# A change to a kernel

A Trainium2 kernel in raw Bass. Each change is traced through the code before it is run; then its result is given, and at the end why.

## The inputs

The reference program's inputs, by name, type and shape:

~~~text
x: float32 [8, 1024, 512]
cond_1024: float32 [8, 512]
L0_cond_Wqkv: float32 [512, 1536]
L0_cond_bqkv: float32 [1536]
L0_cond_Wproj: float32 [512, 512]
L0_cond_bproj: float32 [512]
L0_cond_W1: float32 [512, 2048]
L0_cond_b1: float32 [2048]
L0_cond_W2: float32 [2048, 512]
L0_cond_b2: float32 [512]
L0_cond_Wt: float32 [512, 3072]
L0_cond_bt: float32 [3072]
L0_cond_g1: float32 [512]
L0_cond_be1: float32 [512]
L0_cond_g2: float32 [512]
L0_cond_be2: float32 [512]
L1_cond_w_proj: float32 [1024, 512]
L1_cond_b_proj: float32 [1024]
L1_cond_rms_weight: float32 [512]
~~~

## The kernel

This version passes the check below. Parts that the changes do not touch are left out, as marked.

~~~python
# ... lines 1 to 3 stand in the diff
from concourse import mybir
def build_block(nc, t, out):
    fp32 = mybir.dt.float32
    fp32r = mybir.dt.float32r
    ALU = mybir.AluOpType
    ACT = mybir.ActivationFunctionType
    AX = mybir.AxisListType
    B, L, D = t["x"].shape
    P = 128
    H, HD = 16, 32
# ... lines 14 to 16 left out
    CH = 512
    NCH = L // CH
    TT = CH // P
    NG = H * HD // P
    GH = P // HD
    KT = L // P
    LN_EPS, RMS_EPS, Q_EPS = 1e-5, 1e-6, 1e-5
    SCALE = float(HD) ** -0.5
    ROUND = 12582912.0
    NC = B * NCH
    RAW = 3 * D // 2
    WR = t["w_projT"].shape[1] // P
    BT, GAMMA, BETA, BQK, B1 = 0, (24, 32), (28, 36), 40, 48
    GATE1, GATE1_BIAS, GATE2, GATE2_BIAS, RMS_SCALE, RMS_SHIFT = range(6)
    PARTS = 3 * HD
    ROWS = PARTS + 2
    NU = B * NG * NCH
# ... lines 34 to 54 stand in the diff
        def sem(name):
            return whole.enter_context(nc.semaphore(name))
        def sems(name, n):
            return [sem(f"{name}{i}") for i in range(n)]
        ALIGN, COARSE = 32, 512
        holes = [[-(-nc.sbuf_base // ALIGN) * ALIGN, nc.sbuf_top // ALIGN * ALIGN]]
        class Region:
            def __init__(self, top=False):
                self.spans, self.top = [], top
            def __call__(self, name, shape, dt=fp32, coarse=False):
# ... lines 65 to 73 left out
                if self.top:
                    self.spans.append((at, hole[1]))
                    hole[1] = at
                else:
                    self.spans.append((hole[0], at + size))
                    hole[0] = at + size
                return nc.alloc_sbuf_tensor_at(name, shape, dt, offset=at)
            def close(self):
                cuts = sorted([list(x) for x in self.spans] + [x for x in holes if x[0] < x[1]])
                holes[:] = []
                for lo, hi in cuts:
                    if holes and holes[-1][1] == lo:
                        holes[-1][1] = hi
                    else:
                        holes.append([lo, hi])
        keep = Region()
        ident = keep("ident", [P, P], coarse=True)
        ones = keep("ones", [P, HD])
# ... lines 92 to 120 left out
        siluT = s0("siluT", [P, KD, HD])
# ... lines 122 to 132 left out
        cqT = sq("cqT", [P, KD, HD])
# ... lines 134 to 138 left out
        early = Region(top=True)
        wproj_region = Region(top=True)
        k_stack = [early("k_stack0", [ROWS, GH, L], fp32r)]
        q_stack = [None, early("q_stack1", [ROWS, GH, CH], fp32r)]
        v_group = [early("v_group0", [P, KT, P], coarse=True)]
        q_stack[0] = early("q_stack0", [ROWS, GH, CH], fp32r)
        max_part = early("max_part", [P, N_MAX])
        max_q = early("max_q", [P, GH * TT])
        negmax_hi = early("negmax_hi", [GH * TT, P], fp32r)
        negmax_lo = early("negmax_lo", [GH * TT, P], fp32r)
        probs_own = [early("probs0", [P, GH, CH], coarse=True)]
# ... lines 150 to 154 left out
        k_stack.append(s2("k_stack1", [ROWS, GH, L], fp32r))
        q_stack.append(s2("q_stack2", [ROWS, GH, CH], fp32r))
        probs_own += [s2(f"probs{kt}", [P, GH, CH], coarse=True) for kt in range(1, KT - ROTATING)]
        probs_round = [s2(f"probs_round{i}", [P, GH, CH], coarse=True) for i in range(ROTATING)]
        v_group.append(s2("v_group1", [P, KT, P], coarse=True))
        attn = [s2("attn_other", [P, NG, L]), project_region("attn_last", [P, NG, L])]
        attn_hi = [project_region(f"attn_hi{i}", [P, NG, P], fp32r) for i in range(2)]
        attn_lo = [project_region(f"attn_lo{i}", [P, NG, P], fp32r) for i in range(2)]
# ... lines 163 to 165 left out
        den_inv = project_region("den_inv", [P, CH // HD])
# ... lines 167 to 170 left out
        early.close()
# ... lines 172 to 177 left out
        def piece_buffers(count):
            for n in range(len(w1_hi), len(w1_hi) + count):
                w1_hi.append(s3(f"w1_hi{n}", [P, KD, HB * P], fp32r))
                w1_lo.append(s3(f"w1_lo{n}", [P, KD, HB * P], fp32r))
                w2_hi.append(s3(f"w2_hi{n}", [P, HB, D], fp32r))
                w2_lo.append(s3(f"w2_lo{n}", [P, HB, D], fp32r))
# ... lines 184 to 195 left out
        x1.append(s3("x1_1", [P, TT, D]))
# ... lines 197 to 199 left out
        psum = whole.enter_context(nc.psum_tensor("psum", [P, 8, 512], fp32))
# ... lines 201 to 217 left out
        pe_proj1, act_qk, dve_evict1 = sem("pe_proj1"), sem("act_qk"), sem("dve_evict1")
# ... lines 219 to 225 left out
                                            sem("a_cq"), sem("a_out_bias"))
        a_wproj = sem("a_wproj")
        pe_smax, dve_smax, dve_gather = sem("pe_smax"), sem("dve_smax"), sem("dve_gather")
        dve_neghi = sem("dve_neghi")
        pe_st, act_exp, pe_pv, act_weighted = (sem("pe_st"), sem("act_exp"), sem("pe_pv"),
                                               sem("act_weighted"))
        pe_merged = sem("pe_merged")
        pool_sum, pe_den, dve_turned, dve_recip, dve_spread, dve_attn = (
            sem("pool_sum"), sem("pe_den"), sem("dve_turned"), sem("dve_recip"),
# ... lines 235 to 240 stand in the diff
        a_wr, act_w12, pool_w12 = sems("a_wr", 3), sem("act_w12"), sem("pool_w12")
        a_x1, a_g1b, a_r3, a_y = sems("a_x1", 2), sem("a_gate1_bias"), sem("a_rows3"), sems("a_y", 2)
        a_gr, pool_x1 = sem("a_gated_read"), sem("pool_x1")
        dve_norm2, act_sqrt2, dve_xn2 = sem("dve_norm2"), sem("act_sqrt2"), sem("dve_xn2")
        pe_tr2, dve_full2, act_h2, dve_lo2 = (sem("pe_tr2"), sem("dve_full2"), sem("act_h2"),
                                              sem("dve_lo2"))
        pe_up, act_g, act_ghi, dve_glo, pe_down = (sem("pe_up"), sem("act_g"), sem("act_ghi"),
                                                   sem("dve_glo"), sem("pe_down"))
# ... lines 249 to 273 left out
        def wp_piece(r):
            k, part = divmod(r, WR // KD)
# ... lines 276 to 280 left out
        POOL_STEPS = [(what, POOL_ORDER[i - 1:i] == "-") for i, what in enumerate(POOL_ORDER)
# ... lines 282 to 284 left out
        MERGED = [to for _, to in PAIRS.values()]
        LAST_SUMS = [kt for kt in SUMS if kt not in MERGED]
        def sums_done(u, kt):
            return len(SUMS) * u + (LAST_SUMS if u == NU - 2 else SUMS).index(kt) + 1
        def sp_stage1(sp):
# ... lines 290 to 314 left out
            for c in range(NC):
                b, half = divmod(c, NCH)
                for j in range(2 * KD):
                    n = c * 2 * KD + j
                    sp.wait_ge(act_qk, n + 1)
                    sp.wait_ge(dve_evict1, c * 12 + j + 1)
# ... lines 321 to 350 left out
                for i in range(TT):
                    n = c * TT + i
                    at = half * CH + i * P
                    sp.wait_ge(dve_evict1, c * 12 + 8 + i + 1)
# ... lines 355 to 364 left out
        def load_xT_part(sp, c, k):
            b, half = divmod(c, NCH)
# ... lines 367 to 369 left out
        def load_x_part(sp, c, i):
            b, half = divmod(c, NCH)
# ... lines 372 to 383 left out
        def x_chunk(c):
            b, half = divmod(c, NCH)
# ... lines 386 to 434 left out
        def load_keys(sp, G, parts=(0, 1, 2)):
            b, g = divmod(G, NG)
            at = D + g * P
            for n in parts:
                part = n % 2
                sp.dma_start(
                    k_stack[G % 2][n * HD:(n + 1) * HD, :, :].bitcast(fp32),
                    qk_dram[b, part, at:at + P, :].rearrange("(h d) t -> d h t", h=GH)
                ).then_inc(a_k[G % 2], 16)
        def load_values(sp, G):
            b, g = divmod(G, NG)
# ... lines 446 to 448 left out
        def load_q(sp, u):
            G, h = divmod(u, NCH)
            b, g = divmod(G, NG)
            for n, part in enumerate((0, 0, 1)):
                sp.dma_start(
                    q_stack[u % 3][n * HD:(n + 1) * HD, :, :].bitcast(fp32),
                    qk_dram[b, part, g * P:(g + 1) * P, h * CH:(h + 1) * CH]
                    .rearrange("(h d) t -> d h t", h=GH)).then_inc(a_q[u % 3], 16)
        def send_max(sp, u):
            sp.wait_ge(dve_neghi, u + 1)
            sp.wait_ge(dve_smax, ring_of_send(u) + 1)
            if u >= 3:
                sp.wait_ge(pe_st, (u - 2) * 32)
            for n, m in enumerate((negmax_hi, negmax_lo)):
                sp.dma_start(q_stack[u % 3][PARTS + n:PARTS + n + 1, :, :].bitcast(fp32),
                             m[:, :].bitcast(fp32)).then_inc(a_m[u % 3], 16)
        def ring_of_send(u):
            if u == 0:
                return N_MAX
            return N_MAX * (u + 1) + u
# ... lines 469 to 477 left out
        def pe_norm_rows(pe, half, n):
            if half == 0:
                pe.wait_ge(act_silu, 1)
                pe.wait_ge(a_wt[(0, 2)[n]], 16)
                bank = MM[2 + n]
            else:
# ... lines 484 to 488 left out
                bank = SIDE
            for k in range(KD):
                i = pe.matmul(psum[k * HD:(k + 1) * HD, bank, :], siluT[:, k, :],
# ... lines 492 to 512 left out
        def pe_side_work(pe, step):
# ... lines 514 to 518 left out
            elif k in (2, 3):
# ... lines 520 to 522 left out
                for kk in range(KD):
                    i = pe.matmul(psum[kk * HD:(kk + 1) * HD, (SIDE, TR[0])[half], :], siluT[:, kk, :],
# ... lines 525 to 538 left out
                i.then_inc(pe_side, 1)
            elif k == 43:
                for n in range(2):
                    if n == 0:
                        pe.wait_ge(side_free, 6)
                    for kk in range(KD):
                        i = pe.matmul(psum[kk * HD:(kk + 1) * HD, (SIDE, TR[0])[n], :], cqT[:, kk, :],
                                      wp[:, kk, n * D:(n + 1) * D], start=True, stop=True)
                    i.then_inc(pe_side, 1)
# ... lines 548 to 553 stand in the diff
                return
            at.n += 1
            G = u // NCH
            h, rest = divmod(n, TT * NCH)
            i, kh = divmod(rest, NCH)
# ... lines 559 to 574 stand in the diff
            for n in range(2):
                pe_norm_rows(pe, 0, n)
            pe.wait_ge(pool_const, 2)
            pe_norm_vectors(pe, 0)
            for f in range(KD):
                pe_features(pe, f)
            def early():
                if at.n < N_MAX + LEAD:
                    pe_maximum(pe, at)
            pe_first_products(pe)
            for c in range(NC):
                hi, lo = hT[c % 2]
                last = c == NC - 1
                for j in range(3 * KD):
# ... lines 589 to 592 left out
                    if n >= len(MM):
                        pe.wait_ge(dve_evict1, n - len(MM) + 1)
# ... lines 595 to 605 left out
                        if last and j == 2 * KD:
                            pe_send_max(pe, at, 0)
                        cut = slice((j - 2 * KD) * P, (j - 2 * KD + 1) * P)
                        terms = [(hi[:, k, cut], lo[:, k, cut], wqkv_hi[:, k, 2 * D:3 * D],
                                  wqkv_lo[:, k, 2 * D:3 * D]) for k in range(KD)]
                    if last and 1 <= j <= KD:
                        early()
                    if n >= len(MM):
                        three_pass(pe, psum[:, bank1(n), :], terms,
                                   early if last and j else None).then_inc(pe_proj1, 1)
                    if j < 2 * KD:
                        pe_side_work(pe, side_step(c, j))
        def pe_first_products(pe):
            hi, lo = hT[0]
            pe.wait_ge(act_rows, 2)
            for k in range(KD):
                pe.wait_ge(act_feat, k + 1)
                pe.wait_ge(dve_lo, k + 1)
                pe.wait_ge(act_wsplit, k + 1)
                pe.wait_ge(pool_wsplit, k + 1)
                for j in range(len(MM)):
                    cut = slice(j * P, (j + 1) * P)
                    left, right, out = wqkv_hi[:, k, cut], hi[:, k, :], psum[:, bank1(j), :]
# ... lines 629 to 633 left out
        def act_stage1(act):
# ... lines 635 to 647 left out
            for c in range(NC):
                last = c == NC - 1
                if last:
                    act.wait_ge(a_wproj, 16)
                    act.wait_ge(side_free, 8)
                    act.activation(wproj_hi[:, :, :], probs_own[0][:, :, :],
                                   ACT.Copy).then_inc(act_wprojhi, 1)
# ... lines 655 to 672 left out
            act.activation(exp_probe[:, :], ones[:, 0:1], ACT.Exp)
# ... lines 674 to 679 left out
        def act_norm_rows(act, half, n):
# ... lines 681 to 683 left out
            act.activation(ln_rows[:, n, :], psum[:, SIDE if half else MM[2 + n], :],
                           ACT.Copy).then_inc(act_rows, 1)
        def act_split_wqkv(act, n, k):
            act.wait_ge(a_wraw[k], 16 * (n + 1))
            act.activation(wqkv_hi[:, k, n * RAW:(n + 1) * RAW], wqkv_raw[k][:, :],
                           ACT.Copy).then_inc(act_wsplit, 1)
# ... lines 690 to 721 left out
        def dve_normalise(dve):
            dve.wait_ge(act_sqrt1, 1)
            for i in range(TT):
                s = dve.tensor_scalar(xn[:, i, :], x_in[:, i, :], moments[:, i, 0:1],
                                      inv_std[:, i:i + 1], ALU.subtract, ALU.mult)
# ... lines 727 to 758 left out
        def dve_feature(dve, c, f):
# ... lines 760 to 772 left out
            if c:
                dve.tensor_tensor(h_full[n % 2][:, :], xT_bufs[c % 2][:, f, :], spread[:, 0:CH],
                                  ALU.subtract).then_inc(dve_centred, 1)
# ... lines 776 to 782 left out
        def dve_feature_lo(dve, c, f):
# ... lines 784 to 788 left out
            dve.scalar_tensor_tensor(hT[c % 2][1][:, f, :], h_full[n % 2][:, :],
                                     ln_shift[:, 0, f, b:b + 1],
                                     hT[c % 2][0][:, f, :].bitcast(fp32), ALU.add,
                                     ALU.subtract).then_inc(dve_lo, 1)
        def dve_fold_rows(dve, out, bias, n, bank=SIDE):
            for k in range(KD):
                if k:
                    dve.wait_ge(dve_part, n * (KD - 1) + k)
                i = dve.tensor_tensor(out, psum[k * HD:k * HD + B, bank, :], out if k else bias,
                                      ALU.add)
                i.then_inc(dve_part if k < KD - 1 else side_free, 1)
        def dve_side_work(dve, step):
# ... lines 801 to 835 left out
            elif k is not None and 12 <= k < 12 + 3 * WR:
                r, part = divmod(k - 12, 3)
                o, i = wq_tmp[r % 2], wp_piece(r)
                n = 12 + 5 * r
                if part == 0:
# ... lines 841 to 844 left out
                    dve.tensor_scalar(o[:, :], o[:, :], ROUND, -1.0, ALU.subtract,
# ... lines 846 to 850 left out
                else:
                    dve.wait_ge(dve_side, n + 3)
                    dve.tensor_tensor(o[:, :], o[:, :], i, ALU.subtract).then_inc(dve_side, 1)
                    dve.wait_ge(dve_side, n + 4)
                    dve.tensor_tensor(i, i, o[:, :], ALU.add).then_inc(dve_side, 1)
            elif k == 36:
# ... lines 857 to 873 left out
                dve.tensor_scalar(cq_tmp[:, :], cq_tmp[:, :], ROUND, -128.0, ALU.subtract,
# ... lines 875 to 879 left out
                dve.tensor_tensor(cq_tmp[:, :], cq_tmp[:, :], cq[:, :],
                                  ALU.subtract).then_inc(dve_side, 1)
# ... lines 882 to 896 left out
                dve.wait_ge(side_free, 8)
                dve.scalar_tensor_tensor(emb[:, 0, :], emb[:, 0, :], 1.0, out_bias[:, 2, :],
                                         ALU.add, ALU.mult).then_inc(dve_rows, 3)
        def dve_maximum(dve, at):
            u, n = divmod(at.n, N_MAX)
            if u >= NU:
                return
            at.n += 1
# ... lines 905 to 911 stand in the diff
                dve.wait_ge(dve_smax, at.turn)
                if u:
                    dve.wait_ge(pe_smax, ring_of_send(u - 1) + 1)
                dve.tensor_reduce(max_q[:, :],
                                  max_part[:, :].rearrange("p (n k) -> p n k", k=NCH), axis=AX.X,
                                  op=ALU.max).then_inc(dve_gather, 1)
        def dve_send_max(dve, at, u):
# ... lines 919 to 925 stand in the diff
            dve.scalar_tensor_tensor(negmax_lo[:, :], psum[0:GH * TT, bank, 0:P], -1.0,
                                     negmax_hi[:, :].bitcast(fp32), ALU.mult,
                                     ALU.subtract).then_inc(dve_smax, 1)
            at.turn += 1
        def dve_stage1(dve, at):
            dve.wait_ge(pool_const, 2)
            dve.tensor_reduce(fold[:, :], ident[:, :].rearrange("p (k b) -> p b k", b=HD)[:, 0:B, :],
                              axis=AX.X, op=ALU.add).then_inc(dve_fold, 1)
# ... lines 934 to 944 left out
            def early(count):
                for _ in range(count):
                    if at.n < N_MAX + LEAD:
                        dve_maximum(dve, at)
            for c in range(NC):
                last = c == NC - 1
                for j in range(2 * KD):
                    n = c * 2 * KD + j
                    if last and j:
                        early(KD + 1 if j <= KD else KD)
# ... lines 955 to 958 left out
                    dve.scalar_tensor_tensor(o[:, 1, :], psum[:, bank1(c * 12 + j), :],
                                             cols[:, BQK + j:BQK + j + 1],
                                             o[:, 0, :].bitcast(fp32), ALU.add,
                                             ALU.subtract).then_inc(dve_evict1, 1)
# ... lines 963 to 970 left out
                for i in range(TT):
                    n = c * TT + i
                    if last:
                        early(KD)
                    dve.wait_ge(pe_proj1, c * 12 + 8 + i + 1)
                    if n == 0:
                        dve.wait_ge(a_bv, 16)
                    if n >= 3:
                        dve.wait_ge(a_v[n % 3], 16 * (n // 3))
                    dve.tensor_tensor(v_out[n % 3][:, :], psum[:, bank1(c * 12 + 8 + i), :],
                                      bv[:, :], ALU.add).then_inc(dve_evict1, 1)
        def pool_stage1(pool):
            pool.memset(ident[:, :], 0.0).then_inc(pool_const, 1)
            pool.wait_ge(pool_const, 1)
            pool.affine_select(out=ident[:, :], in_=ident[:, :], compare_op=ALU.not_equal,
                               fill=1.0, base=0, pattern=[[-1, P]],
                               channel_multiplier=1).then_inc(pool_const, 1)
            pool.memset(siluT[:, :, :], 0.0).then_inc(pool_pad, 1)
            pool.memset(ones[:, :], 1.0).then_inc(pool_const, 1)
            for n in range(2):
                for k in range(KD):
                    pool.wait_ge(act_wsplit, n * KD + k + 1)
                    cut = slice(n * RAW, (n + 1) * RAW)
                    pool.tensor_tensor(wqkv_lo[:, k, cut], wqkv_raw[k][:, :],
                                       wqkv_hi[:, k, cut].bitcast(fp32),
                                       ALU.subtract).then_inc(pool_wsplit, 1)
# ... lines 997 to 1004 left out
            pool.memset(k_stack[0][PARTS:ROWS, :, :].bitcast(fp32), 1.0).then_inc(pool_ones, 1)
# ... lines 1006 to 1008 left out
            pool.tensor_tensor(wproj_lo[:, :, :], probs_own[0][:, :, :],
                               wproj_hi[:, :, :].bitcast(fp32),
                               ALU.subtract).then_inc(pool_wprojlo, 1)
        def sp_attention(sp):
# ... lines 1013 to 1017 left out
            for u in range(NU - 1):
                G, half = divmod(u, NCH)
                b = u // PER_B
                tile = u - PROJ_LAG
# ... lines 1022 to 1028 left out
                if u % PER_B == 2 and b:
                    if b >= 2:
                        sp.wait_ge(dve_gated, 8 * (b - 1))
                    load_gates(sp, b)
                values = 0
                for what in ORDER:
# ... lines 1035 to 1049 left out
        def store_gated(sp, n):
            b, i = divmod(n, KT)
            sp.wait_ge(dve_gated, n + 1)
            sp.dma_start(gated_dram[b, i * P:(i + 1) * P, :],
                         gated[n % 2][:, :]).then_inc(a_gated[n % 2], 16)
        def pe_score(pe, u, kt, h):
            G = u // NCH
            n = (u * KT + kt) * GH + h
# ... lines 1058 to 1062 left out
            else:
                pe.wait_ge(dve_evict1, NC * 12 - 4 + n)
            pe.matmul(psum[:, ST[n % 3], :], k_stack[G % 2][0:ROWS, h, kt * P:(kt + 1) * P],
                      q_stack[u % 3][0:ROWS, h, :], start=True, stop=True).then_inc(pe_st, 1)
        def pe_values(pe, u, kt):
            G = u // NCH
            pe.wait_ge(act_exp, (u * KT + kt + 1) * GH)
            if kt == 0:
                pe.wait_ge(a_vg[G % 2], 16 * (G // 2 + 1))
                if u:
                    pe.wait_ge(act_weighted, u)
                else:
                    pe.wait_ge(dve_evict1, NC * 12)
            for h in range(GH):
                i = pe.matmul(psum[h * HD:(h + 1) * HD, PV_BANK, :],
                              v_group[G % 2][:, kt, h * HD:(h + 1) * HD],
# ... lines 1079 to 1098 stand in the diff
            left, right = ((hi, wproj_hi), (hi, wproj_lo), (lo, wproj_hi))[kind]
            i = pe.matmul(psum[:, bank, :], left[:, k, :], right[:, k, :], start=m == 0,
                          stop=m == 3 * KD - 1)
            if m == 3 * KD - 1:
                i.then_inc(pe_proj2, 1)
        def pe_project(pe, n, bank):
            for m in range(3 * KD):
                pe_project_product(pe, n, bank, m)
        def pe_attention(pe, at):
            for u in range(NU - 1):
                scores, values, products = 0, 0, 0
                for what in ORDER:
                    if what == "s":
                        pe_score(pe, u, *divmod(scores, GH))
                        scores += 1
                    elif what == "m":
                        pe_maximum(pe, at)
                    elif what == "!":
                        pe_send_max(pe, at, u + 1)
                    elif what == "V":
                        if values >= PV_LAG:
                            pe_values(pe, u, values - PV_LAG)
                        elif u:
                            pe_values(pe, u - 1, values - PV_LAG + KT)
                        values += 1
# ... lines 1124 to 1132 stand in the diff
            if b < B - 1:
                act.wait_ge(dve_attn, PER_B * (b + 1))
            else:
                act.wait_ge(dve_attn, NU - 1 if i < KT // 2 else NU)
            if n >= 2:
# ... lines 1138 to 1143 stand in the diff
                act.wait_ge(dve_attn, u - 1)
            act.activation(weighted[u % 2][:, :], psum[:, PV_BANK, :],
                           ACT.Copy).then_inc(act_weighted, 1)
        def act_wait_for_stage1(act, kt):
            if kt == 0:
                act.wait_ge(pool_wprojlo, 1)
            elif kt == 1:
                act.wait_ge(pe_proj1, NC * 12)
            elif kt == 4:
                act.wait_ge(dve_evict1, NC * 12)
# ... lines 1154 to 1156 left out
        def act_wait_for_buffer(act, u, kt):
# ... lines 1158 to 1164 left out
            else:
                act.wait_ge(pe_pv, KT * (u - 1) + kt + 1)
                if kt % 2 and u == NU - 1:
                    act.wait_ge(pe_merged, MERGED.index(kt) + 1)
# ... lines 1169 to 1172 left out
        def act_exponential(act, u, kt, h):
# ... lines 1174 to 1177 left out
            n = (u * KT + kt) * GH + h
            act.wait_ge(pe_st, n + 1)
            act.activation(probs(u, kt)[:, h, :], psum[:, ST[n % 3], :],
                           ACT.Exp, scale=SCALE).then_inc(act_exp, 1)
        def act_attention(act):
            for u in range(NU - 1):
                tile = u - PROJ_LAG
                scores = 0
                for what in ORDER:
                    if what == "s":
                        act_exponential(act, u, *divmod(scores, GH))
                        scores += 1
                    elif what == "w" and u:
# ... lines 1191 to 1200 stand in the diff
                dve.wait_ge(dve_evict1, NC * 12)
                for i in range(3):
                    dve.wait_ge(a_qk[i], 16 * ((NC * 8 + 2 - i) // 3))
                    dve.wait_ge(a_v[i], 16 * ((NC * 4 + 2 - i) // 3))
            dve.wait_ge(pe_den, u + 1)
            if u:
                dve.wait_ge(dve_recip, u)
            dve.transpose(den_turned[:, :], psum[:, den_bank(u), :]).then_inc(dve_turned, 1)
        def dve_recip_columns(dve, u):
# ... lines 1210 to 1212 left out
            dve.reciprocal(den_inv[:, :], den_turned[:, :].rearrange("p (n q) -> p n q", q=HD)
                           [:, :, 0]).then_inc(dve_recip, 1)
        def dve_spread_columns(dve, u):
            dve.wait_ge(dve_recip, u + 1)
            dve.transpose(psum[:, den_bank(u), :].rearrange("p (n q) -> p n q", q=HD),
                          den_inv[:, :].unsqueeze(2).to_broadcast([P, CH // HD, HD])
                          ).then_inc(dve_spread, 1)
        def dve_normalise_attention(dve, u):
            G, half = divmod(u, NCH)
            b, g = divmod(G, NG)
            dve.wait_ge(dve_spread, u + 1)
# ... lines 1224 to 1230 stand in the diff
            b = n // KT
            dve.wait_ge(pe_proj2, n + 1)
            if n % KT == 0:
                dve.wait_ge(a_g[b % 2], 16 * (b // 2 + 1))
            if n >= 2:
# ... lines 1236 to 1241 stand in the diff
                    if what == "m":
                        dve_maximum(dve, at)
# ... lines 1244 to 1250 stand in the diff
                        dve_recip_columns(dve, u - 1)
                    elif what == "p" and u:
# ... lines 1253 to 1263 stand in the diff
        def pool_pair(pool, u, which):
            of, to = PAIRS[which]
            pool.wait_ge(act_exp, (u * KT + to + 1) * GH)
            pool.wait_ge(pe_pv, KT * u + to + 1)
            pool.dma_start(out=probs(u, to)[:, :, :], in_=probs(u, of)[:, :, :],
                           accum_op=ALU.add).then_inc(a_pair[which], 16)
        def pool_add(pool, u, kt):
            total = probs(u, KT - ROTATING)
            first = kt == SUMS[0]
            if first:
                pool.wait_ge(act_exp, (u * KT + KT - ROTATING + 1) * GH)
# ... lines 1275 to 1279 left out
            else:
                pool.wait_ge(act_exp, (u * KT + kt + 1) * GH)
            pool.tensor_tensor(total[:, :, :], total[:, :, :], probs(u, kt)[:, :, :],
                               ALU.add).then_inc(pool_sum, 1)
        def pool_attention(pool):
# ... lines 1285 to 1287 left out
            pool.memset(k_stack[1][PARTS:ROWS, :, :].bitcast(fp32), 1.0).then_inc(pool_ones, 1)
            pool.wait_ge(pe_proj1, NC * 12)
            pool.wait_ge(dve_evict1, NC * 12)
            for i in range(3):
                pool.wait_ge(a_qk[i], 16 * ((NC * 8 + 2 - i) // 3))
                pool.wait_ge(a_v[i], 16 * ((NC * 4 + 2 - i) // 3))
            pool.wait_ge(pool_ones, 2)
            for u in range(NU - 1):
                for what, before in POOL_STEPS:
                    v = u - before
                    if v < 0:
# ... lines 1299 to 1314 stand in the diff
            at = n * HB
            if which == 0:
                return (raw[:, :].rearrange("p (a b) -> p a b", a=KD),
                        t["W1"].rearrange("(k p) m -> p k m", p=P)[:, :, at * P:(at + HB) * P],
                        w1_hi[n], w1_lo[n])
            return (raw[:, :].rearrange("p (a b) -> p a b", a=HB),
                    t["W2"].rearrange("(k p) m -> p k m", p=P)[:, at:at + HB, :],
                    w2_hi[n], w2_lo[n])
# ... lines 1323 to 1328 left out
        def act_weights(act, m):
            view, _, hi, _ = weight_view(m)
            act.wait_ge(a_wr[m % 3], 16 * (m // 3 + 1))
            act.activation(hi[:, :, :], view, ACT.Copy).then_inc(act_w12, 1)
        def pool_weights(pool, m):
# ... lines 1334 to 1336 left out
            pool.tensor_tensor(lo[:, :, :], view, hi[:, :, :].bitcast(fp32),
                               ALU.subtract).then_inc(pool_w12, 1)
        def load_x1(sp, c):
            b, half = divmod(c, NCH)
# ... lines 1341 to 1343 left out
        def load_gated(sp, c):
            b, half = divmod(c, NCH)
# ... lines 1346 to 1367 left out
        def sp_tail(sp):
            for tile in range(LEFT[0] - 1, LEFT[4]):
# ... lines 1370 to 1372 left out
            sp.wait_ge(pe_proj2, LEFT[4])
            load_rows3(sp, 0)
            loaded = 3
            for n, tile in enumerate(LEFT[4:], 4):
                store_gated(sp, tile)
                if n in (4, 5, 7, 9):
                    load_weights(sp, loaded)
                    loaded += 1
            return TAIL_SPLITS, loaded
        def pe_merged_denominators(pe, n):
            u = NU - 2
            if n == 0:
# ... lines 1385 to 1396 stand in the diff
                              probs(NU - 1, kt)[:, h, :], start=kt == 0, stop=kt == LAST)
            if kt == LAST:
                i.then_inc(pe_den, 1)
        def pe_tail(pe):
            u = NU - 1
            scores, values, merged, dens, products = 0, 0, 0, 0, 0
            for what in LAST_ORDER:
                if what == "s":
                    pe_score(pe, u, *divmod(scores, GH))
# ... lines 1406 to 1417 left out
                elif what == "d":
                    pe_last_denominators(pe, dens)
                    dens += 1
                elif what == "J":
                    n, m = divmod(products, 3 * KD)
                    if m == 0:
                        pe_wait_left_bank(pe, n)
                    pe_project_product(pe, LEFT[n], left_bank(LEFT[n]), m)
                    products += 1
            for n, tile in enumerate(LEFT[4:], 4):
                pe_wait_left_bank(pe, n)
                pe_project(pe, tile, left_bank(tile))
                if n in (5, 7):
                    pe_transpose_h(pe, 0, (n - 5, n - 4))
# ... lines 1432 to 1437 stand in the diff
                pe.wait_ge(dve_gated, LEFT[n - 3] + 1)
        def act_tail(act):
            u = NU - 1
            scores, values = 0, 0
            for what in LAST_ORDER:
                if what == "s":
                    act_exponential(act, u, *divmod(scores, GH))
                    scores += 1
                    if scores in (3, 14, 24, 32):
                        act_project(act, LEFT[1 + (3, 14, 24, 32).index(scores)])
# ... lines 1448 to 1452 left out
            act_project(act, LEFT[5])
# ... lines 1454 to 1457 left out
            act.wait_ge(dve_gated, LEFT[2])
            act_weights(act, 0)
            act_weights(act, 1)
            act_project(act, LEFT[6])
            act_weights(act, 2)
            act_project(act, LEFT[7])
            act_transpose_h(act, 0, (0, 1))
            act_project(act, LEFT[8])
            act_project(act, LEFT[9])
            act_transpose_h(act, 0, (2, 3))
            for m in range(3, TAIL_SPLITS):
                act_weights(act, m)
            return TAIL_SPLITS
        def dve_tail(dve):
            def normalise(v):
                dve_turn(dve, v)
                dve_recip_columns(dve, v)
                dve_spread_columns(dve, v)
# ... lines 1476 to 1482 stand in the diff
            gate(2)
            dve_moments_mlp(dve, 0)
            dve_rows_mlp(dve, 0)
            gate(3)
            normalise(NU - 1)
            gate(4)
            gate(5)
            dve_transpose_h(dve, 0, (0, 1))
# ... lines 1491 to 1498 left out
        def pool_residual_part(pool, c, k):
            what, half = divmod(k, 2)
# ... lines 1501 to 1512 left out
        def pool_tail(pool):
            pool_project(pool, LEFT[1])
            for what, before in POOL_STEPS:
                if before and int(what) not in MERGED:
# ... lines 1517 to 1519 left out
            pool_project(pool, LEFT[2])
            pool_residual_part(pool, 0, 2)
            pool_residual_part(pool, 0, 3)
            for n in (3, 4, 5):
                pool_project(pool, LEFT[n])
            pool.wait_ge(pe_den, NU)
            pool.wait_ge(act_weighted, NU)
            for m in range(3):
                pool_weights(pool, m)
                pool_project(pool, LEFT[6 + m])
            pool_project(pool, LEFT[9])
# ... lines 1531 to 1533 left out
        def sp_mlp(sp, done, loaded):
            for c in range(NC + 1):
                b, half = divmod(c, NCH)
# ... lines 1537 to 1568 left out
        def store_y(sp, c, n):
            b, half = divmod(c, NCH)
# ... lines 1571 to 1587 left out
        def pe_up_tile(pe, c, i):
            piece, at = divmod(i, HB)
# ... lines 1590 to 1596 left out
            elif n == 0:
                pe.wait_ge(act_weighted, NU)
                pe.wait_ge(dve_attn, NU)
            elif n == 1:
                pe.wait_ge(dve_gated, B * KT - 1)
# ... lines 1602 to 1606 left out
        def pe_down_tile(pe, c, i):
            piece, at = divmod(i, HB)
# ... lines 1609 to 1613 left out
            for m in range(TT):
                if i == 0:
                    if c:
                        pe.wait_ge(dve_y2, (c - 1) * TT + m + 1)
                    elif m == 0:
                        pe.wait_ge(dve_gated, B * KT)
                pe_down_products(pe, n, m).then_inc(pe_down, 1)
        def pe_down_products(pe, n, m):
            i = n % KM
            piece, at = divmod(i, HB)
# ... lines 1624 to 1660 left out
        def act_transpose_h(act, c, blocks):
            for f in blocks:
# ... lines 1663 to 1666 left out
                act.activation(h_hi[:, f, :], work[f % 2][:, :], ACT.Copy).then_inc(act_h2, 1)
# ... lines 1668 to 1703 left out
        def act_mlp(act, done):
            for c in range(NC + 1):
                if 0 < c < NC:
                    act_transpose_h(act, c, range(KD))
                if c < NC:
                    for i in range(KM):
                        if c == 0 and done < 2 * NPC:
                            if done == NPC:
                                act.wait_ge(dve_gated, B * KT)
                                act.wait_ge(pe_proj2, B * KT)
# ... lines 1714 to 1743 left out
        def dve_rows_mlp(dve, c):
# ... lines 1745 to 1748 left out
            for i in range(TT):
                s = dve.tensor_scalar(xn_mlp[:, i, :], x_tile[:, i, :], moments2[:, i, 0:1],
                                      inv_std2[:, i:i + 1], ALU.subtract, ALU.mult)
            s.then_inc(dve_xn2, 1)
        def dve_transpose_h(dve, c, blocks):
# ... lines 1754 to 1768 left out
            for f in blocks:
# ... lines 1770 to 1772 left out
                dve.tensor_tensor(h_lo[:, f, :], work[f % 2][:, :], h_hi[:, f, :].bitcast(fp32),
                                  ALU.subtract).then_inc(dve_lo2, 1)
        def dve_up_tile(dve, c, i):
# ... lines 1776 to 1779 left out
            dve.tensor_tensor(g_parts[n % 3][:, 1, :], g_full[n % 2][:, :],
                              g_parts[n % 3][:, 0, :].bitcast(fp32),
                              ALU.subtract).then_inc(dve_glo, 1)
# ... lines 1783 to 1867 left out
        def pool_mlp(pool, done):
            for c in range(NC + 1):
                if c < NC:
                    for i in range(KM):
                        if c == 0 and done < 2 * NPC:
                            if done == NPC:
                                pool.wait_ge(dve_gated, B * KT)
                                pool.wait_ge(pe_proj2, B * KT)
# ... lines 1876 to 1933 left out
def kernel(**inputs):
    import concourse.bacc as bacc
    from concourse.bass_utils import run_bass_kernel_spmd
# ... lines 1937 to 1957 left out
~~~

## The check

Each version is built for the chip and then run in the instruction-level simulator with its race detector on. The run must end, and the outputs must be finite and agree with the reference within bounds. A version can fail by a data race, a semaphore race, a deadlock, NaN or inf, wrong values, a read of memory that it has not written, or a refusal by the build. The simulator fills memory that was never written with NaN and refuses most reads of bytes that still belong to an earlier tile.

## Change 1, to the kernel above

~~~diff
--- before.py
+++ after.py
@@ -1,3 +1,4 @@
+import collections
 import numpy as np
 from contextlib import ExitStack
 import concourse.bass as bass
@@ -34,21 +35,22 @@
     NGRP = B * NG
     PER_B = NG * NCH
     N_MAX = GH * TT * NCH
-    ORDER = ("smmssmsmVgVwmmsssmmVmsmsmsmasmsVsmsmmssmsVV!ss"
-             "msmsmsmsmsVtrDpVsssnmmsmsjjjmjjmjjsmjmmsjjmsjmj")
-    POOL_ORDER = "-1-3A-7Bl56"
+    ORDER = ("ssgmmmssmsmawVVsslmmsmmsVmsmsmsmsmsmsVV!ssmsmsm"
+             "smmsmsmtsrpmsVDVVjsjnsmmjjmsjjmjjsmmjsmssmjsmjj")
+    POOL_ORDER = "-6-3A-7B51"
     LAST = KT - 1
     LEAD = N_MAX - ORDER.split("!")[0].count("m")
     PV_LAG = 2
     ROTATING = 4
     PAIRS = {"A": (0, 1), "B": (2, 3)}
     PROJ_LAG = PER_B + 1
+    EARLY = N_MAX + 1 + LEAD
     LAST_ORDER = ("sss" + "J" * 12 + "sVVee" + "sJsJsJsJVdD" + "sJsJsJsJVd" * 6 + "J" * 8 + "Vd")
     LEFT = list(range(NU - 1 - PROJ_LAG, B * KT))
     HB = 2
     NPC = KM // HB
     TR, SIDE, MM = (0, 1), 2, (3, 4, 5, 6, 7)
-    SMAX, ST, PV_BANK, DEN_BANK = (0, 1, 2), (3, 4, 5), 6, 7
+    SMAX, ST, PV_BANK, SPARE = (0, 1, 2), (3, 4, 5), 6, 7
     ACC, TR2, UP = (0, 1, 2, 3), (4, 5), (6, 7)
     whole = ExitStack()
     with whole:
@@ -235,6 +237,7 @@
             sem("dve_spread"), sem("dve_attn"))
         act_ahi, pool_alo, pe_proj2, dve_gated = (sem("act_ahi"), sem("pool_alo"),
                                                   sem("pe_proj2"), sem("dve_gated"))
+        act_hicopy, dve_alo = sem("act_hi_copy"), sem("dve_alo")
         a_k, a_q, a_m, a_vg = sems("a_k", 2), sems("a_q", 3), sems("a_m", 3), sems("a_vg", 2)
         a_gated, a_g = sems("a_gated", 2), sems("a_g", 2)
         a_pair = {"A": sem("a_pair01"), "B": sem("a_pair23")}
@@ -548,6 +551,37 @@
         class Place:
             def __init__(self):
                 self.n, self.turn = 0, 0
+        def bank_plan():
+            turns = [(SMAX[n % 3], dve_smax, n - 2) for n in range(EARLY)]
+            dens, products, copies = {}, {}, {}
+            free = collections.deque((turns[n][0], dve_smax, n + 1)
+                                     for n in range(EARLY - 3, EARLY))
+            free.append((SPARE, dve_evict1, NC * 12))
+            maxima = N_MAX + LEAD
+            for u in range(NU - 1):
+                tile = u - PROJ_LAG
+                for what in ORDER:
+                    if what == "!" or what == "m" and maxima < NU * N_MAX:
+                        turns.append(free.popleft())
+                        free.append((turns[-1][0], dve_smax, len(turns)))
+                        maxima += what == "m"
+                    elif what == "D" and u:
+                        dens[u - 1] = free.popleft()
+                    elif what == "n" and u:
+                        free.append((dens[u - 1][0], dve_attn, u))
+                    elif what == "j" and tile >= 0 and tile not in products:
+                        products[tile] = free.popleft()
+                    elif what == "g" and tile >= 1:
+                        free.append((products[tile - 1][0], dve_gated, tile))
+                    elif what == "a" and tile >= 0:
+                        copies[tile] = free.popleft()
+                    elif what == "l" and tile >= 0:
+                        free.append((copies[tile][0], dve_alo, tile + 1))
+            return turns, dens, products, copies
+        TURNS, DENS, PRODUCTS, COPIES = bank_plan()
+        TAIL_DEN = PRODUCTS[LEFT[0] - 1][0]
+        LAST_DEN, *LEFT_BANKS = [bank for bank in (*SMAX, SPARE) if bank != TAIL_DEN]
+        LEFT_BANKS.append(TAIL_DEN)
         def pe_maximum(pe, at):
             u, n = divmod(at.n, N_MAX)
             if u >= NU:
@@ -559,16 +593,18 @@
             if n == 0:
                 pe.wait_ge(a_q[u % 3], 48 * (u // 3 + 1))
                 pe.wait_ge(a_k[G % 2], 48 * (G // 2 + 1))
-            if at.turn >= 3:
-                pe.wait_ge(dve_smax, at.turn - 2)
-            pe.matmul(psum[:, SMAX[at.turn % 3], :], q_stack[u % 3][0:PARTS, h, i * P:(i + 1) * P],
+            bank, freed, count = TURNS[at.turn]
+            if count > 0:
+                pe.wait_ge(freed, count)
+            pe.matmul(psum[:, bank, :], q_stack[u % 3][0:PARTS, h, i * P:(i + 1) * P],
                       k_stack[G % 2][0:PARTS, h, kh * CH:(kh + 1) * CH], start=True,
                       stop=True).then_inc(pe_smax, 1)
             at.turn += 1
         def pe_send_max(pe, at, u):
-            pe.wait_ge(dve_smax, at.turn - 2)
+            bank, freed, count = TURNS[at.turn]
+            pe.wait_ge(freed, count)
             pe.wait_ge(dve_gather, u + 1)
-            pe.transpose(psum[0:GH * TT, SMAX[at.turn % 3], 0:P], max_q[:, :],
+            pe.transpose(psum[0:GH * TT, bank, 0:P], max_q[:, :],
                          ident[:, :]).then_inc(pe_smax, 1)
             at.turn += 1
         def pe_stage1(pe, at):
@@ -905,7 +941,7 @@
             dve.wait_ge(pe_smax, at.turn + 1)
             if n == 0 and u:
                 dve.wait_ge(dve_gather, u)
-            dve.reduce_max(max_part[:, n:n + 1], psum[:, SMAX[at.turn % 3], :],
+            dve.reduce_max(max_part[:, n:n + 1], psum[:, TURNS[at.turn][0], :],
                            AX.X).then_inc(dve_smax, 1)
             at.turn += 1
             if n == N_MAX - 1:
@@ -919,7 +955,7 @@
             dve.wait_ge(pe_smax, at.turn + 1)
             if u:
                 dve.wait_ge(a_m[(u - 1) % 3], 32 * ((u - 1) // 3 + 1))
-            bank = SMAX[at.turn % 3]
+            bank = TURNS[at.turn][0]
             dve.tensor_scalar(negmax_hi[:, :], psum[0:GH * TT, bank, 0:P], -1.0, None,
                               ALU.mult).then_inc(dve_neghi, 1)
             dve.wait_ge(dve_neghi, u + 1)
@@ -1079,20 +1115,24 @@
                               probs(u, kt)[:, h, :], start=kt == 0, stop=kt == LAST)
             i.then_inc(pe_pv, 1)
         def pe_denominators(pe, u):
-            if u - PROJ_LAG >= 0:
-                pe.wait_ge(dve_gated, u - PROJ_LAG + 1)
-            elif u:
-                pe.wait_ge(dve_attn, u)
+            if u == NU - 2:
+                bank = TAIL_DEN
+            else:
+                bank, freed, count = DENS[u]
+                pe.wait_ge(freed, count)
             pe.wait_ge(pool_sum, sums_done(u, (LAST_SUMS if u == NU - 2 else SUMS)[-1]))
             for h in range(GH):
-                i = pe.matmul(psum[h * HD:(h + 1) * HD, DEN_BANK, :], ones[:, :],
+                i = pe.matmul(psum[h * HD:(h + 1) * HD, bank, :], ones[:, :],
                               probs(u, KT - ROTATING)[:, h, :], start=u < NU - 2, stop=True)
             i.then_inc(pe_den, 1)
         def pe_project_product(pe, n, bank, m):
             hi, lo = attn_hi[n % 2], attn_lo[n % 2]
             if m == 0:
                 pe.wait_ge(act_ahi, n + 1)
-                pe.wait_ge(pool_alo, n + 1)
+                if n < LEFT[0]:
+                    pe.wait_ge(dve_alo, n + 1)
+                else:
+                    pe.wait_ge(pool_alo, n - LEFT[0] + 1)
                 if n == 0:
                     pe.wait_ge(pool_wprojlo, 1)
             k, kind = divmod(m, 3)
@@ -1124,9 +1164,10 @@
                     elif what == "D" and u:
                         pe_denominators(pe, u - 1)
                     elif what == "j" and u - PROJ_LAG >= 0:
+                        bank, freed, count = PRODUCTS[u - PROJ_LAG]
                         if products == 0:
-                            pe.wait_ge(dve_attn, u)
-                        pe_project_product(pe, u - PROJ_LAG, DEN_BANK, products)
+                            pe.wait_ge(freed, count)
+                        pe_project_product(pe, u - PROJ_LAG, bank, products)
                         products += 1
         def act_project(act, n):
             b, i = divmod(n, KT)
@@ -1138,6 +1179,12 @@
                 act.wait_ge(pe_proj2, n - 1)
             act.activation(attn_hi[n % 2][:, :, :], attn[b % 2][:, :, i * P:(i + 1) * P],
                            ACT.Copy).then_inc(act_ahi, 1)
+        def act_copy_high(act, n):
+            bank, freed, count = COPIES[n]
+            act.wait_ge(freed, count)
+            act.wait_ge(act_ahi, n + 1)
+            act.activation(psum[:, bank, :], attn_hi[n % 2][:, :, :].bitcast(fp32)
+                           .rearrange("p g t -> p (g t)"), ACT.Copy).then_inc(act_hicopy, 1)
         def act_weigh(act, u):
             act.wait_ge(pe_pv, KT * (u + 1))
             if u >= 2:
@@ -1191,10 +1238,11 @@
                         act_weigh(act, u - 1)
                     elif what == "a" and tile >= 0:
                         act_project(act, tile)
+                        act_copy_high(act, tile)
                         if u == NU - 2:
                             act_project(act, LEFT[0])
         def den_bank(u):
-            return SMAX[0] if u == NU - 1 else DEN_BANK
+            return LAST_DEN if u == NU - 1 else TAIL_DEN if u == NU - 2 else DENS[u][0]
         def dve_turn(dve, u):
             if u == 0:
                 dve.wait_ge(pe_proj1, NC * 12)
@@ -1224,7 +1272,7 @@
             dve.wait_ge(act_weighted, u + 1)
             if u % PER_B == 0 and b >= 2:
                 dve.wait_ge(act_ahi, 8 * (b - 1))
-                dve.wait_ge(pool_alo, 8 * (b - 1))
+                dve.wait_ge(dve_alo, 8 * (b - 1))
             dve.tensor_tensor(attn[b % 2][:, g, half * CH:(half + 1) * CH], weighted[u % 2][:, :],
                               psum[:, den_bank(u), :], ALU.mult).then_inc(dve_attn, 1)
         def dve_gate(dve, n, bank):
@@ -1236,6 +1284,14 @@
                 dve.wait_ge(a_gated[n % 2], 16 * (n // 2))
             dve.tensor_tensor(gated[n % 2][:, :], psum[:, bank, :], gates[b % 2][:, :],
                               ALU.mult).then_inc(dve_gated, 1)
+        def dve_project(dve, n):
+            b, i = divmod(n, KT)
+            dve.wait_ge(act_hicopy, n + 1)
+            if n >= 2:
+                dve.wait_ge(pe_proj2, n - 1)
+            dve.tensor_tensor(attn_lo[n % 2][:, :, :], attn[b % 2][:, :, i * P:(i + 1) * P],
+                              psum[:, COPIES[n][0], :].rearrange("p (g t) -> p g t", g=NG),
+                              ALU.subtract).then_inc(dve_alo, 1)
         def dve_attention(dve, at):
             for u in range(NU - 1):
                 for what in ORDER:
@@ -1244,7 +1300,7 @@
                     elif what == "!":
                         dve_send_max(dve, at, u + 1)
                     elif what == "g" and u - PROJ_LAG >= 1:
-                        dve_gate(dve, u - PROJ_LAG - 1, DEN_BANK)
+                        dve_gate(dve, u - PROJ_LAG - 1, PRODUCTS[u - PROJ_LAG - 1][0])
                     elif what == "t" and u:
                         dve_turn(dve, u - 1)
                     elif what == "r" and u:
@@ -1253,11 +1309,12 @@
                         dve_spread_columns(dve, u - 1)
                     elif what == "n" and u:
                         dve_normalise_attention(dve, u - 1)
+                    elif what == "l" and u - PROJ_LAG >= 0:
+                        dve_project(dve, u - PROJ_LAG)
         def pool_project(pool, n):
             b, i = divmod(n, KT)
             pool.wait_ge(act_ahi, n + 1)
-            if n >= 2:
-                pool.wait_ge(pe_proj2, n - 1)
+            pool.wait_ge(pe_proj2, n - 1)
             pool.tensor_tensor(attn_lo[n % 2][:, :, :], attn[b % 2][:, :, i * P:(i + 1) * P],
                                attn_hi[n % 2][:, :, :].bitcast(fp32),
                                ALU.subtract).then_inc(pool_alo, 1)
@@ -1299,16 +1356,12 @@
                         continue
                     if what in PAIRS:
                         pool_pair(pool, v, what)
-                    elif what == "l":
-                        if u - PROJ_LAG >= 0:
-                            pool_project(pool, u - PROJ_LAG)
-                        if u == NU - 2:
-                            pool_project(pool, LEFT[0])
-                    else:
+                    elif v < NU - 2 or int(what) not in MERGED:
                         pool_add(pool, v, int(what))
+            pool_project(pool, LEFT[0])
         ALL_MAXIMA = ring_of_send(NU - 1) + 1
         def left_bank(n):
-            return (SMAX[1], SMAX[2], DEN_BANK)[(n - LEFT[0]) % 3]
+            return LEFT_BANKS[(n - LEFT[0]) % 3]
         def weight_view(m):
             n, which = divmod(m, 2)
             raw = w_raw[m % 3]
@@ -1385,12 +1438,13 @@
                 pe.wait_ge(dve_gated, LEFT[0])
             pe.wait_ge(a_pair["AB"[n]], 16 * (u + 1))
             for h in range(GH):
-                i = pe.matmul(psum[h * HD:(h + 1) * HD, DEN_BANK, :], ones[:, :],
+                i = pe.matmul(psum[h * HD:(h + 1) * HD, TAIL_DEN, :], ones[:, :],
                               probs(u, MERGED[n])[:, h, :], start=n == 0, stop=False)
             i.then_inc(pe_merged, 1)
         def pe_last_denominators(pe, kt):
             if kt == 0:
                 pe.wait_ge(dve_smax, ALL_MAXIMA)
+                pe.wait_ge(dve_attn, NU - 2)
             pe.wait_ge(act_exp, ((NU - 1) * KT + kt + 1) * GH)
             for h in range(GH):
                 i = pe.matmul(psum[h * HD:(h + 1) * HD, den_bank(NU - 1), :], ones[:, :],
@@ -1432,6 +1486,7 @@
         def pe_wait_left_bank(pe, n):
             if n < 2:
                 pe.wait_ge(dve_smax, ALL_MAXIMA)
+                pe.wait_ge(dve_attn, NU - 2)
             elif n == 2:
                 pe.wait_ge(dve_attn, NU - 1)
             else:
@@ -1476,7 +1531,7 @@
                 dve_normalise_attention(dve, v)
             def gate(n):
                 dve_gate(dve, LEFT[n], left_bank(LEFT[n]))
-            dve_gate(dve, LEFT[0] - 1, DEN_BANK)
+            dve_gate(dve, LEFT[0] - 1, TAIL_DEN)
             gate(0)
             normalise(NU - 2)
             gate(1)
~~~

### Trace

1. Inventory, in diff order.
   - Import: `collections`.
   - Constants: new `ORDER` (drives PE, ACT, DVE and SP), new `POOL_ORDER`, new `EARLY = N_MAX + 1 + LEAD`; `DEN_BANK` becomes `SPARE` (bank 7). `LEAD` is derived from `ORDER`, so it moves too.
   - Semaphores: `act_hicopy`, `dve_alo`.
   - `bank_plan`: hands out banks 0, 1, 2, 7 for maxima, denominators, products and copies.
   - `pe_maximum`, `pe_send_max`, and the DVE maximum and send: the bank comes from `TURNS`, on PE the wait too.
   - `pe_denominators`, `pe_project_product`: planned banks; `pe_project_product` waits on `dve_alo` or `pool_alo`.
   - `act_copy_high`: copies `attn_hi` to PSUM; `dve_project` writes `attn_lo` from that copy.
   - `den_bank`, `dve_gate` callers, the `attn` reuse wait.
   - Pool: `pool_project` only for `LEFT[0]` onward; `pool_add` skipped for merged sums at the end.
   - Tail: `TAIL_DEN`, `left_bank`, extra `dve_attn >= NU - 2` waits.

2. Sizes. `bank1(c * 12 + j)` over `3 * KD` gives KD = 4, and D = 512. The literal 8 in `8 * (b - 1)` beside `PER_B` and `KT` fits KT = 8, so L = 1024, NCH = 2, TT = 4, GH = 4, NG = 4, PER_B = 8, N_MAX = 4·4·2 = 32.

3. Letters of the new `ORDER`. Is every kind still complete? The first line has 19 `s`, 18 `m`, 5 `V`; the second has 13 `s`, 14 `m`, 3 `V`, 12 `j`. Totals are 32 `s`, 32 `m`, 8 `V`, 12 `j`, which match KT·GH, N_MAX, KT and 3·KD. That closes.

4. Letters before `!`. New: `mmm` 3, `m` 4, `m` 5, `mm` 7, `mm` 9, then six in `msmsmsmsmsms`, 15. So `LEAD` = 32 − 15 = 17. Old: 2, 3, 4, 6, 8, 12, 13, 14, 16, 17, so `LEAD` was 15. The cap `at.n < N_MAX + LEAD` in both stage-1 `early` helpers rises from 47 to 49, and `EARLY` is 32 + 1 + 17 = 50 turns.

5. The plan takes for granted that stage 1 performs all 50 turns. Does it? `dve_stage1` was not edited. In the last chunk: `if last and j: early(KD + 1 if j <= KD else KD)` over j = 0..7. j = 1..4 offers 4·5 = 20, j = 5..7 offers 3·4 = 12, together 32. Then `for i in range(TT)` with `early(KD)` offers 4·4 = 16. The printed total is 48. The old cap of 47 sat under 48; the new cap of 49 does not.

6. PE side: `early()` once for j = 1..4, plus `early` handed to `three_pass` for j = 1..11. The body of `three_pass` is left out; a call per k gives 4 + 11·4 = 48, and 32 of those precede `pe_send_max(pe, at, 0)` at j = 8. That equals the DVE's 32 before its value loop. Even if PE issued one more, the DVE count in step 5 would remain 48. Lines 963 to 970 of `dve_stage1` are left out; the printed calls show no forty-ninth.

7. Follow 48 forward. `at.n` = 48 is unit 1 with 16 maxima done; `at.turn` = 49 (48 maxima and one send). At u = 0 of attention there are 15 `m` before `!`, so 31 of unit 1's 32 maxima are done and `at.turn` = 64. `dve_maximum` increments `dve_gather` only under `n == N_MAX - 1`, which is n = 31, the missing one.

8. At `!`, PE runs `pe_send_max(pe, at, 1)`: `pe.wait_ge(dve_gather, u + 1)` needs 2 while the value is 1. DVE runs `dve_send_max(dve, at, 1)`: `dve.wait_ge(pe_smax, at.turn + 1)` needs 65. PE has made 64 increments and its next is the transpose behind the gather wait. The next `m`, which would complete unit 1, stands after `!` on both queues. Neither can advance. If PE had done 49 in stage 1, `pe_smax` would be 65 and DVE would pass that wait, but `dve_gather` would still be 1 and PE would still stay at `!`.

9. Could the plan's own waits hang first? Turns 0 to 49 keep banks n % 3 and the wait n − 2, equal to the old scheme. After them, the deque is (2, 48), (0, 49), (1, 50) of `dve_smax`, then SPARE behind `dve_evict1`. PE's actual turn 49 takes bank 1 with count 47. Turn 50 takes bank `50 % 3` = 2 with count 48. These are reachable, and PE and DVE read the same `TURNS[at.turn]`, so everything up to `!` proceeds.

10. Denominator order in a middle unit: DVE's `t` comes before PE's `D`, with one `m` between. At `t` all four banks are in the deque, since product and copy are released at `g` and `l`. That `m` takes the first and `D` the second, both released by maxima before `t`. No cycle is found here.

11. Product and copy banks, tile T. The product bank is taken at the first `j` and returned at the next unit's `g` behind `dve_gated >= T + 1`. The copy is taken at `a`, returned at `l` behind `dve_alo`. The fourth `m` of a unit gets the old product bank and waits for the gate. Bank ownership is closed by those waits, which matters because the Trainium skill (PSUM page) says that two engines in one bank and quadrant at once collide.

12. New operands. `act_copy_high` writes 512 fp32 words, exactly one bank, from SBUF after `act_ahi >= n + 1`. `dve_project` reads one SBUF and one PSUM tensor after `act_hicopy >= n + 1`, so it keeps to the one-PSUM-input rule, and waits for `pe_proj2 >= n - 1` before reusing `attn_lo[n % 2]`. Both are legal and ordered.

13. Pool and tail. `pool_alo` now starts at `LEFT[0]`, and PE's `n - LEFT[0] + 1` matches. The added `dve_attn >= NU - 2` guards the new tail banks. The run does not get that far on the count above.

14. Weighing. The printed offers of early maxima add up to 48 against a lead needing 49, and the first `!` then leaves PE waiting on `dve_gather` = 2 and DVE unable to produce it, on every schedule. Only an unseen extra call in `dve_stage1`, matched on PE, would undo this. The forecast is a deadlock in the first attention unit.

Verdict before the run: it deadlocks (chance of passing: 14 in 100).

### Result

The version deadlocked.

~~~text
DeadlockException: Deadlock detected!
simulate(): machine quiescent with 16 timeline(s) still parked — deadlock:
  Core 0: DVE waits for PE, PE waits for DVE.
  Core 0: DVE is stuck at I-11890 (EventSemaphore, just before kernel.py:959): pe_smax (Sem158) is 64 and must be >= 65. PE I-24221 (Matmult, kernel.py:607) would add 1, but PE is stuck at it; 2047 more instructions would add to it.
  Core 0: PE is stuck at I-24221 (Matmult, kernel.py:607): dve_gather (Sem160) is 1 and must be >= 2. DVE I-11898 (TensorReduce, kernel.py:951) would add 1, but comes 5 instructions after I-11890, where DVE is stuck; 62 more instructions would add to it.
  Core 0: SP is stuck at I-1037 (EventSemaphore, just before kernel.py:466): dve_neghi (Sem161) is 1 and must be >= 2. DVE I-11891 (TensorScalarPtr, kernel.py:959) would add 1, but comes 1 instruction after I-11890, where DVE is stuck; 62 mo
~~~

## Trying a fix

Steps 4 to 8 found it: `LEAD` 17 asks stage 1 for 49 maxima, but 48 are made. The 64 of `pe_smax` (48 + 1 + 15) and `dve_gather` at 1 confirm both counts. A sixteenth `m` before `!` makes `LEAD` 16, leaving both stage-1 loops alone.

~~~diff
--- before.py
+++ after.py
@@ -36,5 +36,5 @@
     PER_B = NG * NCH
     N_MAX = GH * TT * NCH
-    ORDER = ("ssgmmmssmsmawVVsslmmsmmsVmsmsmsmsmsmsVV!ssmsmsm"
+    ORDER = ("ssgmmmssmsmawVVsslmmsmmsVmsmsmsmsmsmsVmV!sssmsm"
              "smmsmsmtsrpmsVDVVjsjnsmmjjmsjjmjjsmmjsmssmjsmjj")
     POOL_ORDER = "-6-3A-7B51"
~~~

`LEAD` becomes 16 and `EARLY` 49, so stage 1's 48 maxima plus 16 reach 64 before the first `!`, and `dve_gather` can reach 2. All letter totals stay. The moved `m` crosses only `s`, `V` and `!`, so each unit's pops before `D`, `j`, `g` and `a` keep their number; only the bank rotation starts one turn earlier. The risk is a second fault in the new banks or tail, or in the left-out SP loads. Chance of passing: 85 in 100.

The patched version passed the check.

The run confirms that 48 maxima from stage 1 and 16 before `!` suffice (not run on a chip). The patch cures the fault without adding a wait; it gives up the fifteen-`m` placement, so `LEAD` is 16. The forecast's "each unit's pops before `D`, `j`, `g` and `a` keep their number" is false for `u == NU - 2`: no `m` pops after `!` there, so `D` and `j` have one more pop before them.

## Why change 1 failed

A cap in an `early` helper stops calls but creates none, so the offers of the stage-1 loops must reach `N_MAX + LEAD`; this comes from the code's arithmetic. The old `LEAD` of 15 needed only 47 of the 48 offers, which protected the same lines. A chip would hang too: the Trainium skill's page on debugging hangs lists unsatisfiable semaphore waits as a cause (not run on a chip).

The trace in hindsight. The verdict before the run was right. Step 5 decided it with 32 + 16 = 48 offers against 49, and steps 7 and 8 followed it to the two waits named.

Step 6 guessed one `early` call per k inside the unprinted `three_pass`, giving 4 + 44 = 48 on PE; the reported state fits that count. Steps 5 and 6 also left open an unseen forty-ninth call in `dve_stage1`, and the place where DVE stopped rules it out. It stands in front of the `tensor_scalar` of `dve_send_max`; after 49 in stage 1 it would have stopped in `dve_maximum` instead.

The code of the bank plan and the operands of step 12 are unchanged in the patched version. The figures of step 9 are not: `EARLY` is now 49, so the planned stage-1 turns end at 48 and the rotation after them starts one turn earlier.

To carry over. When an edit to an order string changes a derived lead or cap, count how many times the unedited prologue loops on each engine can actually call the capped helper. A cap limits work and does not supply it, so the count must reach the number that the later loops assume.
